# Moving the early pairs' routing prefix counts to another PSUM bank, with the routing steps and PE waits rescheduled around the move

A Trainium2 kernel in raw Bass, reviewed for correctness before it was run.

## The reference

~~~python
import numpy as np
import jax
import jax.numpy as jnp
def _softmax(x, axis=-1):
    return jax.nn.softmax(x, axis=axis)
def _gelu(x):
    return jax.nn.gelu(x, approximate=True)
def _silu(x):
    return jax.nn.silu(x)
def _sigmoid(x):
    return jax.nn.sigmoid(x)
def _layernorm(x, axis=-1, eps=1e-05):
    m = jnp.mean(x, axis=axis, keepdims=True)
    v = jnp.var(x, axis=axis, keepdims=True)
    return (x - m) / jnp.sqrt(v + eps)
def _scatter_add(tgt, idx, src, axis=0):
    return tgt.at[idx].add(src)
def _segment_sum(src, seg, n):
    return jax.ops.segment_sum(src, seg, n)
kernel_name = 'mk_seq_preln_d1_jaxref_r8_34f60e'
def setup_inputs(seed: int=0):
    np.random.seed(seed)
    _w = jnp.asarray
    def _L0_attn_setup():
        import jax, jax.numpy as jnp
        import numpy as np
        EPS = 1e-05
        NUM_HEADS = 16
        FEATURE_DIM = 16
        CHUNK = 64
        def _phi(x):
            f = x.shape[-1]
            return (x[..., :, None] * x[..., None, :]).reshape(*x.shape[:-1], f * f)
        key = jax.random.key(seed)
        ks = jax.random.split(key, 5)
        b, l, d = (4, 256, 128)
        h, f = (NUM_HEADS, FEATURE_DIM)
        hd = d // h
        scale = 0.02
        return {'hidden_states': jax.random.normal(ks[0], (b, l, d), jnp.float32), 'Wq': jax.random.normal(ks[1], (d, h * f), jnp.float32) * scale, 'Wk': jax.random.normal(ks[2], (d, h * f), jnp.float32) * scale, 'Wv': jax.random.normal(ks[3], (d, h * hd), jnp.float32) * scale, 'Wo': jax.random.normal(ks[4], (h * hd, d), jnp.float32) * scale}
    _L0_attn_in = _L0_attn_setup()
    def _L0_ffn_setup():
        import jax, jax.numpy as jnp
        import numpy as np
        B, S, D, E, K = (4, 256, 128, 8, 2)
        H = 4 * D
        key = jax.random.key(seed)
        ks = jax.random.split(key, 4)
        sc = lambda n: 1.0 / np.sqrt(n)
        return {'x': jax.random.normal(ks[0], (B, S, D), jnp.float32), 'gate_w': jax.random.normal(ks[1], (D, E), jnp.float32) * sc(D), 'gate_b': jnp.zeros((E,), jnp.float32), 'w1': jax.random.normal(ks[2], (E, D, H), jnp.float32) * sc(D), 'b1': jnp.zeros((E, H), jnp.float32), 'w2': jax.random.normal(ks[3], (E, H, D), jnp.float32) * sc(H), 'b2': jnp.zeros((E, D), jnp.float32)}
    _L0_ffn_in = _L0_ffn_setup()
    _d = {'L0_attn_hidden_states': _L0_attn_in['hidden_states'], 'L0_attn_Wq': _L0_attn_in['Wq'], 'L0_attn_Wk': _L0_attn_in['Wk'], 'L0_attn_Wv': _L0_attn_in['Wv'], 'L0_attn_Wo': _L0_attn_in['Wo'], 'L0_ffn_gate_w': _L0_ffn_in['gate_w'], 'L0_ffn_gate_b': _L0_ffn_in['gate_b'], 'L0_ffn_w1': _L0_ffn_in['w1'], 'L0_ffn_b1': _L0_ffn_in['b1'], 'L0_ffn_w2': _L0_ffn_in['w2'], 'L0_ffn_b2': _L0_ffn_in['b2']}
    _x0 = _d['L0_attn_hidden_states']
    _d['L0_attn_hidden_states'] = jax.random.normal(jax.random.fold_in(jax.random.key(seed), 1), (16, 256, 128), dtype=_x0.dtype)
    del _x0
    return _d
def reference(L0_attn_hidden_states, L0_attn_Wq, L0_attn_Wk, L0_attn_Wv, L0_attn_Wo, L0_ffn_gate_w, L0_ffn_gate_b, L0_ffn_w1, L0_ffn_b1, L0_ffn_w2, L0_ffn_b2):
    def _L0_attn_ref(hidden_states, Wq, Wk, Wv, Wo):
        import jax, jax.numpy as jnp
        import numpy as np
        EPS = 1e-05
        NUM_HEADS = 16
        FEATURE_DIM = 16
        CHUNK = 64
        def _phi(x):
            f = x.shape[-1]
            return (x[..., :, None] * x[..., None, :]).reshape(*x.shape[:-1], f * f)
        b, l, d = hidden_states.shape
        h, f = (NUM_HEADS, FEATURE_DIM)
        hd = d // h
        q = (hidden_states @ Wq).reshape(b, l, h, f).transpose(0, 2, 1, 3)
        k = (hidden_states @ Wk).reshape(b, l, h, f).transpose(0, 2, 1, 3)
        v = (hidden_states @ Wv).reshape(b, l, h, hd).transpose(0, 2, 1, 3)
        q = q * f ** (-0.5)
        n = l // CHUNK
        qc = q.reshape(b, h, n, CHUNK, f)
        kc = k.reshape(b, h, n, CHUNK, f)
        vc = v.reshape(b, h, n, CHUNK, hd)
        phi_q = _phi(qc)
        phi_k = _phi(kc)
        mask = jnp.tril(jnp.ones((CHUNK, CHUNK), dtype=q.dtype))
        def step(carry, inp):
            S, z = carry
            pq, pk, qi, ki, vi = inp
            inter_o = jnp.einsum('bhcf,bhfd->bhcd', pq, S)
            inter_z = jnp.einsum('bhcf,bhf->bhc', pq, z)
            A = jnp.einsum('bhcf,bhsf->bhcs', qi, ki) ** 2 * mask
            intra_o = jnp.einsum('bhcs,bhsd->bhcd', A, vi)
            intra_z = A.sum(-1)
            o = (inter_o + intra_o) / (inter_z + intra_z + EPS)[..., None]
            S = S + jnp.einsum('bhcf,bhcd->bhfd', pk, vi)
            z = z + pk.sum(2)
            return ((S, z), o)
        f2 = f * f
        S0 = jnp.zeros((b, h, f2, hd), q.dtype)
        z0 = jnp.zeros((b, h, f2), q.dtype)
        xs = (jnp.moveaxis(phi_q, 2, 0), jnp.moveaxis(phi_k, 2, 0), jnp.moveaxis(qc, 2, 0), jnp.moveaxis(kc, 2, 0), jnp.moveaxis(vc, 2, 0))
        _, o = jax.lax.scan(step, (S0, z0), xs)
        o = jnp.moveaxis(o, 0, 2).reshape(b, h, l, hd)
        o = o.transpose(0, 2, 1, 3).reshape(b, l, h * hd)
        return o @ Wo
    def _L0_ffn_ref(x, gate_w, gate_b, w1, b1, w2, b2):
        import jax, jax.numpy as jnp
        import numpy as np
        B, S, D, E, K = (4, 256, 128, 8, 2)
        H = 4 * D
        Bx, Sx, Dx = x.shape
        n_exp = w1.shape[0]
        logits = jnp.einsum('bsd,de->bse', x, gate_w) + gate_b
        scores = jax.nn.softmax(logits, axis=-1)
        topk_s, topk_i = jax.lax.top_k(scores, K)
        onehot = jax.nn.one_hot(topk_i, n_exp, dtype=scores.dtype)
        dispatch = jnp.einsum('bske,bsk->bse', onehot, topk_s)
        xf = x.reshape(-1, Dx)
        wf = dispatch.reshape(-1, n_exp)
        out = jnp.zeros_like(xf)
        for i in range(n_exp):
            wi = wf[:, i:i + 1]
            h = jax.nn.relu(xf * wi @ w1[i] + b1[i])
            y = h @ w2[i] + b2[i]
            out = jnp.where(wi > 0, y, out)
        return out.reshape(Bx, Sx, Dx)
    x = L0_attn_hidden_states
    x = x + _L0_attn_ref(_layernorm(x, axis=-1), L0_attn_Wq, L0_attn_Wk, L0_attn_Wv, L0_attn_Wo)
    x = x + _L0_ffn_ref(_layernorm(x, axis=-1), L0_ffn_gate_w, L0_ffn_gate_b, L0_ffn_w1, L0_ffn_b1, L0_ffn_w2, L0_ffn_b2)
    return x
_drawn_inputs = setup_inputs
def setup_inputs(seed=0):
    import zlib
    import numpy as np
    out = dict(_drawn_inputs(seed))
    spreads = {'L0_ffn_gate_b': (0.0, 0.1), 'L0_ffn_b1': (0.0, 0.1), 'L0_ffn_b2': (0.0, 0.1)}
    factors = {}
    for name, (base, spread) in spreads.items():
        noise = np.random.default_rng([zlib.crc32(name.encode()), seed]).standard_normal(out[name].shape)
        drawn = base * np.exp(spread * noise) if base else spread * noise
        out[name] = jnp.asarray(drawn.astype(out[name].dtype))
    for name, factor in factors.items():
        out[name] = (out[name] * factor).astype(out[name].dtype)
    return out
~~~

## The kernel before

This version passed the check below.

Parts that the change does not touch are left out, as marked.

~~~python
import math
import numpy as np
import concourse.bass as bass
from concourse import mybir
from contextlib import ExitStack
def after(engine, semaphore, count):
    if not (isinstance(count, int) and count <= 0):
        engine.wait_ge(semaphore, count)
def attention_moe_kernel(nc, x, Wq, Wk, Wv, Wo, gate_w, gate_b, w1, b1, w2, b2, out):
    fp32 = mybir.dt.float32
    bf16 = mybir.dt.bfloat16
    i32 = mybir.dt.int32
    ALU = mybir.AluOpType
    ACT = mybir.ActivationFunctionType
    AX = mybir.AxisListType
    NB, L, D = x.shape
    P = 128
    NTK = L // P
    H, F, HD = 16, 16, 8
    E, _, FF = w1.shape
    FC = FF // P
    TOK = NB * L
    LN_EPS = 1e-5
    ATT_EPS = 1e-5
    TINY = 1e-30
    Q_SCALE = float(F) ** -0.5
    HG = P // F
    NG = H // HG
    STRIP = 32
    SUB = 16
    GH = P // STRIP
    CH = P // 2
    NK = L // CH
    PLACE = [(c - 1) % NK for c in range(NK)]
    MEETS = [(0, L), (0, L - CH), (CH, L - CH), (2 * CH, L - CH)]
    UNITS = [[(0, 0), (0, 3), (0, 2)], [(0, 1), (1, 1)], [(1, 0), (1, 3), (1, 2)]]
    NU = len(UNITS)
    WIDTH = [sum(MEETS[c][1] - MEETS[c][0] for _, c in unit) for unit in UNITS]
    PAIR = 2
    NP = NB // PAIR
    PT = PAIR * NTK
    DE = D + E
    VW = D // 2 + E
    ROWW = D + 3
    MEAN, FACTOR, IDCOL = D, D + 1, D + 2
    SHIFT = MEAN
    REGION = TOK + P
    PADDED = 3
    NOWHERE = TOK
    TILES = TOK // P + E - 1
    EARLY = NP - 2
    WAVE = EARLY * PT - (E - 1)
    LENGTH = (WAVE, TILES - WAVE)
    PACK, BITS = 8, 3
    WORDS = -(-max(LENGTH) // PACK)
    WIDE = WORDS * PACK
    XR, W1, Y, XW, XWT, HT = 20, 6, 10, 3, 4, 3
    BEGUN = 8
    LAG = 2
    region = nc.dram_tensor("expert_rows", (E * REGION + P, ROWW), fp32, kind="Internal").ap()
    ctx = ExitStack()
    with ctx:
        def sb(name, shape, dt=fp32):
            return ctx.enter_context(nc.sbuf_tensor(name, shape, dt))
        def sem(name):
            return ctx.enter_context(nc.semaphore(name))
        wq_sb = sb("wq_sb", [P, H * F])
        wk_sb = sb("wk_sb", [P, H * F])
        wv_sb = sb("wv_sb", [P, 2, VW])
        wo_sb = sb("wo_sb", [P, DE])
        woT = sb("woT", [P, D])
        gw_sb = sb("gw_sb", [P, E])
# ... lines 73 to 83 left out
        ones = sb("ones", [P, P], bf16)
        minus_half = sb("minus_half", [P, PAIR, NTK])
        parity_i = sb("parity_i", [P, 1], i32)
        parity = sb("parity", [P, 2])
# ... lines 88 to 96 left out
        powers = sb("powers", [1, PACK])
        rows = sb("rows", [P, NB, NTK, ROWW])
        late_small = sb("late_small", [P, 448])
        stats1 = sb("stats1", [P, NB, NTK, 6])
        mv1 = sb("mv1", [P, NB, NTK, 2])
        ve1 = sb("ve1", [P, NB, NTK])
        rstd1 = sb("rstd1", [P, NB, NTK])
        std1 = sb("std1", [P, NB, NTK])
        shift1 = sb("shift1", [P, NB, NTK])
        xn = [sb(f"xn{i}", [P, NTK, D]) for i in range(2)]
        xnT = [sb(f"xnT{i}", [P, L]) for i in range(2)]
        q_sb = [sb(f"q_sb{i}", [P, NG * L]) for i in range(2)]
        k_sb = [sb(f"k_sb{i}", [P, NG, NK, 2, CH]) for i in range(2)]
        v_ext = [sb(f"v_ext{i}", [P, NK, H // 2, STRIP]) for i in range(2)]
        scores = [[sb(f"scores{u}{i}", [P, GH, WIDTH[u]]) for i in range(2 if u < 2 else 1)] for u in range(NU)]
        u_sb = sb("u_sb", [P, L // STRIP, NG, 2, SUB])
        o_sb = sb("o_sb", [P, L // STRIP, NG, 2, HD])
        oT = sb("oT", [P, L])
        stats2 = sb("stats2", [P, NB, NTK, 6])
        ve2 = sb("ve2", [P, NB, NTK])
        rstd2 = sb("rstd2", [P, NB, NTK])
        raw_x = sb("raw_x", [P, NB, NTK, E])
        logit_s = sb("logit_s", [P, PT, E])
        top = sb("top", [P, PT])
# ... lines 121 to 127 left out
        picked = sb("picked", [P, 2, PT, E])
        slot_i = sb("slot_i", [P, NB, NTK], i32)
        ntile_i = sb("ntile_i", [1, E], i32)
        below = sb("below", [1, E, E])
# ... lines 132 to 143 left out
        sc = ctx.enter_context(nc.psum_tensor("sc", [P, GH, 512], fp32))
        av, p5, p6, p7 = [ctx.enter_context(nc.psum_tensor(n, [P, 512], fp32)) for n in ("av", "p5", "p6", "p7")]
        values_in = [bank[:, 0:NK * VW].rearrange("p (c d) -> p c d", c=NK) for bank in (av, p5)]
        projected = [bank[:, 0:NTK * DE].rearrange("p (j d) -> p j d", j=NTK) for bank in (av, p5)]
        def output_bank(b):
            return projected[0 if b < NB - TAIL else 1]
        den, rden = [p7[:, 448 + 32 * i:480 + 32 * i].rearrange("p (n r) -> p n r", r=2) for i in range(2)]
        rstd_p = p7[:, 440:440 + PAIR * NTK].rearrange("p (b j) -> p b j", b=PAIR)
        class Small:
            def __init__(self, bank, at):
                def place(*shape):
                    nonlocal at
                    n = math.prod(shape)
                    ap, at = bank[:, at:at + n], at + n
                    axes = " ".join(f"a{i}" for i in range(len(shape)))
                    return ap.rearrange(f"p ({axes}) -> p {axes}", **{f"a{i}": v for i, v in enumerate(shape) if i})
                self.raw = [place(PAIR, NTK, E) for _ in range(2)]
                self.scaled = place(PT, E)
                self.logit = place(PT, E)
                self.rank = place(PT, E)
                n = PT * E * E
                self.gap = place(PT, E, E)
                at -= n
                self.rsum = bank[:, at:at + PT]
                at += PT
                self.score, self.key, self.place = [
                    bank[:, at + PT * E * i:at + PT * E * (i + 1)].rearrange("p (j e) -> p j e", j=PT) for i in range(3)]
                at += 3 * PT * E
                self.taken = bank[:, at:at + 2 * PT].rearrange("p (n j) -> p n j", n=2)
                at += 2 * PT
                self.factor = bank[:, at:at + PT].rearrange("p (b j) -> p b j", b=PAIR)
        smalls = [Small(p7, 32), Small(late_small, 32)]
        def small(k):
            return smalls[0 if k < EARLY else 1]
        def counted(k):
            bank, at = (p6, 0) if k < EARLY else (p7, NTK * DE)
            return bank[:, at:at + (PT + 1) * E]
        first_k = [p5[:, 0:L], av[:, 0:L]]
        first_q = [p6[:, 0:L], av[:, L:2 * L]]
        turned, centred, gated = p7[:, 0:D], p7[:, D:DE], p7[:, DE:DE + E]
        second_half = p7[:, L:2 * L]
        gate_w_at = wv_sb[:, 0, D // 2:VW]
        up_bank = [[sc[:, 0, :], sc[:, 1, :]], [sc[:, 2, :], sc[:, 3, :]]]
        xw_bank = p6[:, :]
        down_bank = [av[:, :], p5[:, :]]
        wk_in = sem("wk_in")
        wq_in = sem("wq_in")
        wo_in = sem("wo_in")
        wv_in = sem("wv_in")
        gate_in = sem("gate_in")
        bias_in = sem("bias_in")
        moe_w = sem("moe_w")
        pads_in = [sem(f"pads_in{i}") for i in range(REGION // (PADDED * P) + 1)]
        pool_const = sem("pool_const")
        pool_step = sem("pool_step")
        dve_const = sem("dve_const")
        gate_step = sem("gate_step")
        gate_made = sem("gate_made")
        x_in = [sem(f"x_in{b}") for b in range(NB)]
        ln1_step = sem("ln1_step")
        ln1_stats = sem("ln1_stats")
# ... lines 205 to 212 left out
        tn_done = sem("tn_done")
        xnT_ready = sem("xnT_ready")
        q_done = sem("q_done")
        k_done = sem("k_done")
# ... lines 217 to 219 left out
        half_k_ready = [sem(f"half_k_ready{r}") for r in range(2)]
        q_ready = sem("q_ready")
        k_ready = [sem(f"k_ready{r}") for r in range(2)]
        v_done = sem("v_done")
# ... lines 224 to 243 left out
        prefix_done = sem("prefix_done")
        counts_read = sem("counts_read")
        place_step = sem("place_step")
        slots_ready = sem("slots_ready")
# ... lines 248 to 259 left out
        b1_done = sem("b1_done")
        b1_ready = sem("b1_ready")
        down_done = sem("down_done")
        y_begun = sem("y_begun")
# ... lines 264 to 266 left out
        MOE_WEIGHTS = 3 * 16
        CORE, LATE, TAIL, LOGITS, CHOICE, SEND = 1, 2, 3, 4, 5, 6
        PERIODS = range(CORE + 1, NB - 1)
        A, B, C, Z = range(NB - 4, NB)
        LAST = NP - 1
        def values(b):
            return values_in[min(b, 1)]
        def of(p, lag):
            return p - lag if 0 <= p - lag < NB else None
        def pair_of(p, lag):
            return (p - lag) // PAIR if 0 <= p - lag < NB and (p - lag) % PAIR == 0 else None
        def ln1_count(b):
            return b + 1 if b < PAIR else b // PAIR + PAIR
        def ln1_stats_count(b):
            return ln1_count(b) if b < 3 * PAIR else b - 1
        def of_pair(t, k):
            return t[:, PAIR * k:PAIR * k + PAIR]
        def flat(ap):
            return ap.rearrange("p b j -> p (b j)")
# ... lines 286 to 312 left out
        def _(sp):
# ... lines 314 to 350 left out
            for t in range(2):
                load_w1(t, e[t])
            sp.wait_ge(rows_out[0], 16 * EARLY * PT)
            for t in range(WAVE):
                load_rows(t, row[t])
# ... lines 356 to 360 left out
            LEAD, SOME = 4, 4
# ... lines 362 to 365 left out
            for padded in pads_in:
                sp.wait_ge(padded, 16)
            sp.wait_ge(rows_out[1], 16 * (NP - EARLY) * PT)
            for t in range(WAVE, TILES):
                for n in range(WAVE if t == WAVE else t + LEAD - 1, min(t + LEAD, TILES)):
# ... lines 371 to 380 left out
        def _(act):
# ... lines 382 to 393 left out
            def copy_xnT(b):
                act.wait_ge(tn_done, b + 1)
                after(act, v_done, b - 1)
                nc.scalar.copy(xnT[b % 2][:, :], p6[:, 0:L]).then_inc(xnT_ready, 1)
            def copy_q(b):
                act.wait_ge(q_done, b + 1)
                after(act, scored, NU * (b - 1))
                nc.scalar.copy(q_sb[b % 2][:, :], p6[:, :]).then_inc(q_ready, 1)
            def part_k(b):
                act.wait_ge(k_done, b + 1)
# ... lines 404 to 406 left out
            def normalise_x(b):
                act.wait_ge(x_scaled, b // PAIR - 1)
                act.wait_ge(tn_done, b - 1)
                for j in range(NTK):
# ... lines 411 to 434 left out
            act.wait_ge(tn_done, 3)
            nc.scalar.copy(xnT[0][:, :], second_half).then_inc(xnT_ready, 1)
            act.wait_ge(ones_set, 1)
            place_v(0)
# ... lines 439 to 461 left out
            act.wait_ge(b1_done, 1)
            nc.scalar.copy(b1_sb[:, :], p6[:, 0:E * FC]).then_inc(b1_ready, 1)
            part_k(Z)
            square(C, 1)
# ... lines 466 to 494 left out
            normalise(2)
            act.wait_ge(b1_ready, 1)
            for t in range(TILES):
                relu_low(t, e[t])
# ... lines 499 to 507 left out
        def _(pool):
# ... lines 509 to 534 left out
            def norm2_root(k):
                pool.wait_ge(ln2_stats, PAIR * k + PAIR)
                nc.gpsimd.tensor_scalar_add(of_pair(ve2, k), of_pair(rows, k)[:, :, :, FACTOR],
                                            LN_EPS).then_inc(ln2_var, 1)
                pool.wait_ge(ln2_var, k + 1)
                nc.gpsimd.tensor_tensor(of_pair(rstd2, k), of_pair(ve2, k), minus_half[:, :, :],
                                        ALU.pow).then_inc(ln2_rstd, 1)
            def scatter(b, parts=range(NTK)):
                pool.wait_ge(slots_ready, b // PAIR + 1)
                if b % PAIR == 0 and 0 in parts:
                    reach = [min(-(-PT * P * k // (PADDED * P)), REGION // (PADDED * P)) for k in (b // PAIR, b // PAIR + 1)]
                    for i in range(*reach):
                        pool.wait_ge(pads_in[i], 16)
                for j in parts:
                    nc.gpsimd.indirect_dma_start(
                        out=region, out_offset=bass.IndirectOffsetOnAxis(ap=slot_i[:, b, j:j + 1], axis=0),
                        in_=rows[:, b, j, :], in_offset=None).then_inc(rows_out[b // (PAIR * EARLY)], 16)
            norm1_root(0, slice(0, 1))
            nc.gpsimd.memset(v_ext[0][:, :, :, :], 0.0).then_inc(v_blank, 1)
# ... lines 554 to 623 left out
        def _(dve):
# ... lines 625 to 659 left out
            def norm1_scales(b):
                dve.wait_ge(ln1_rstd, ln1_count(b))
                at = slice(b, b + PAIR)
                nc.vector.tensor_copy(rstd_p, rstd1[:, at, :]).then_inc(ln1_copied, 1)
                dve.wait_ge(ln1_copied, b // PAIR - 1)
                nc.vector.scalar_tensor_tensor(out=shift1[:, at, :], in0=mv1[:, at, :, 0], scalar=-1.0, in1=rstd_p,
                                               op0=ALU.mult, op1=ALU.mult).then_inc(x_scaled, 1)
# ... lines 667 to 738 left out
            def route_ahead(k):
# ... lines 740 to 744 left out
                then(5, nc.vector.tensor_tensor(ahead[:, :, :, :], t.gap,
                                                ties[:, :, :].unsqueeze(1).broadcast_to([P, PT, E, E]), ALU.is_ge))
            def route_best(k):
                def then(n, ins):
                    logits_then(k, n, ins)
# ... lines 750 to 769 left out
            def route_onehot(k):
# ... lines 771 to 774 left out
                nc.vector.tensor_tensor(picked[:, 0, :, :], onehot[:, PT:2 * PT, :], small(k).score, ALU.mult)
            def route_place(k):
                dve.wait_ge(prefix_done, k + 1)
                nc.vector.tensor_tensor(small(k).place, counted(k)[:, 0:PT * E].rearrange("p (j e) -> p j e", j=PT),
                                        shared(base[:, :]), ALU.add).then_inc(place_step, 1)
                dve.wait_ge(place_step, 4 * k + 1)
                nc.vector.tensor_tensor(base[:, :], base[:, :], counted(k)[:, PT * E:(PT + 1) * E],
                                        ALU.add).then_inc(counts_read, 1)
            def place_then(k, n, ins):
                ins.then_inc(place_step, 1)
# ... lines 785 to 790 left out
            def route_rows(k):
                def then(n, ins):
                    place_then(k, n, ins)
                factor = small(k).factor
                then(4, nc.vector.tensor_tensor(factor, small(k).taken[:, 0, :].rearrange("p (b j) -> p b j", b=PAIR),
                                                of_pair(rstd2, k), ALU.mult))
                nc.vector.scalar_tensor_tensor(out=of_pair(rows, k)[:, :, :, SHIFT], in0=of_pair(rows, k)[:, :, :, MEAN],
# ... lines 798 to 802 left out
            def tabled(ins):
                ts[0] += 1
                ins.then_inc(table_step, 1)
                dve.wait_ge(table_step, ts[0])
            def table_parts(bank):
                at, parts = 0, []
                for shape in ((E,), (E,), (E,), (E + 1,), (WIDE,), (WIDE, E), (WIDE,), (WORDS, PACK), (WORDS,), (WIDE,)):
                    n = math.prod(shape)
                    ap = bank[0:1, at:at + n]
                    parts.append(ap if len(shape) == 1 else ap.rearrange("p (a b) -> p a b", b=shape[1]))
                    at += n
                return parts
            def over_tiles(ap):
                return ap.unsqueeze(1).broadcast_to([1, WIDE, E])
            def whole(lacking):
                return (P - 1 if lacking else 0) / P - 0.5 + 0.5 / P
            def first_counts(parts):
                ntile, step = parts[0:2]
                dve.wait_ge(counts_read, EARLY)
                dve.wait_ge(q_ready, NB)
                dve.wait_ge(b1_ready, 1)
                tabled(nc.vector.tensor_scalar(ntile_i[:, :], base[0:1, :], 1.0 / P, REGION / P + whole(False),
                                               ALU.mult, ALU.add))
                tabled(nc.vector.tensor_copy(ntile, ntile_i[:, :]))
                nc.vector.tensor_scalar(step, ntile, -float(P), float(REGION), ALU.mult, ALU.add)
            def second_counts(parts):
                ntile, step = parts[0:2]
                dve.wait_ge(counts_read, NP)
                tabled(nc.vector.scalar_tensor_tensor(out=ntile_i[:, :], in0=base[0:1, :], scalar=1.0 / P,
                                                      in1=less[:, :], op0=ALU.mult, op1=ALU.add))
# ... lines 833 to 846 left out
            def tiles_packed(parts):
                tile_e, skipped, skip, weighted = parts[4:8]
                nc.vector.reduce_sum(skip, skipped, AX.X)
                tabled(nc.vector.scalar_tensor_tensor(
                    out=weighted, in0=tile_e.rearrange("p (n k) -> p n k", n=WORDS), scalar=float(E - 1),
                    in1=powers[:, :].unsqueeze(1).broadcast_to([1, WORDS, PACK]), op0=ALU.min, op1=ALU.mult))
            def table_done(parts, w, at):
                skip, weighted, packed, t_row = parts[6:10]
                nc.vector.reduce_sum(packed, weighted, AX.X)
                tabled(nc.vector.tensor_tensor(t_row, skip, at[:, :], ALU.add))
                nc.vector.tensor_scalar(row_i[w][:, :], t_row, float(E * REGION), None, ALU.min)
                nc.vector.tensor_copy(expert_i[w][:, :], packed).then_inc(table_ready[w], 1)
            def first_left(parts):
                cum, had, first_b, more = parts[2], parts[3], parts[4][:, 0:1], parts[6][:, 0:E]
                rest = REGION / P + whole(True)
                tabled(nc.vector.tensor_scalar(upto_w[:, 1:E + 1], cum, float(WAVE), None, ALU.min))
                tabled(nc.vector.scalar_tensor_tensor(out=had[:, 0:E], in0=cum, scalar=float(WAVE), in1=upto_w[:, 0:E],
                                                      op0=ALU.min, op1=ALU.subtract))
                nc.vector.memset(had[:, E:E + 1], 0.0)
                nc.vector.tensor_scalar(first_b, had[:, 0:1], float(P), None, ALU.mult)
# ... lines 867 to 874 left out
            dve.wait_ge(k_ready[0], 1)
            half_queries(1, q_done, q_ready)
            dve.wait_ge(gate_step, 2)
            nc.vector.tensor_copy(xnT[1][:, :], second_half).then_inc(xnT_ready, 1)
            nc.vector.tensor_copy(woT[:, :], turned).then_inc(gate_made, 1)
            half_keys(1, k_ready[0], k_ready[1])
            norm1_apply(2)
            dve.wait_ge(v_blank, 2)
            for i in range(2):
                for r in range(2):
                    last = nc.vector.memset(v_ext[i][CH * r:CH * (r + 1), :, :, SUB * r + HD:SUB * r + HD + 1], 1.0)
            last.then_inc(ones_set, 1)
            dve.wait_ge(gate_step, 3)
            nc.vector.tensor_copy(wo_sb[:, D:DE], gated).then_inc(gate_made, 1)
            part_k(1)
            dve.wait_ge(q_done, 2)
            nc.vector.tensor_copy(q_sb[1][:, :], p6[:, :]).then_inc(q_ready, 1)
            norm1_stats((4, 5), ln1_count(4))
            gate_x(0)
            norm1_apply(3)
            for k in range(PACK):
                nc.vector.memset(powers[:, k:k + 1], float(E ** k))
            nc.vector.memset(upto_w[:, 0:1], 0.0)
            nc.vector.memset(onehot[:, :, :], 0.0)
            dve.wait_ge(pool_step, 6)
            nc.vector.tensor_scalar(upto[:, :, :], ties[0:1, :, :].rearrange("p a b -> p b a"), 0.0, None, ALU.is_gt)
            nc.vector.tensor_scalar(tile_row[:, :], tile_i[:, :], float(P), None, ALU.mult)
            first, second = table_parts(p6), table_parts(p7)
            for p in PERIODS:
                new, core, late, tail, nxt = of(p, 0), of(p, CORE), of(p, LATE), of(p, TAIL), of(p, -1)
                logits, choice = pair_of(p, LOGITS), pair_of(p, CHOICE)
                gate_x(core)
                if tail is not None:
                    residual(tail)
                    norm2_stats(tail)
                if new is not None:
                    part_k(new)
                if pair_of(p, -2) is not None:
                    norm1_scales(p + 2)
                if p + 4 < NB:
                    norm1_stats((p + 4,), ln1_stats_count(p + 4))
                if choice is not None:
                    route_sum(choice)
                    route_score(choice)
                    route_onehot(choice)
                    route_place(choice)
                if late is not None:
                    spread(late)
                    divide(late)
                if choice is not None:
                    route_taken(choice)
                    route_rows(choice)
                if logits is not None:
                    if logits == 0:
                        dve.wait_ge(bias_in, 16)
                    route_logits(logits)
                    route_ahead(logits)
                    route_best(logits)
            gate_x(C)
            residual(A)
            norm2_stats(A)
            part_k(Z)
            route_sum(LAST - 2)
            route_score(LAST - 2)
            route_onehot(LAST - 2)
            route_place(LAST - 2)
            route_taken(LAST - 2)
            route_rows(LAST - 2)
            spread(B)
            divide(B)
            gate_x(Z)
            first_counts(first)
            tiles_before(first)
            tiles_passed(first)
            tiles_packed(first)
            table_done(first, 0, tile_row)
            residual(B)
            norm2_stats(B)
            spread(C)
            divide(C)
            first_left(first)
            residual(C)
            norm2_stats(C)
            e = experts(dve, 0)
            spread(Z)
            divide(Z)
            def relu_high(t, e):
                dve.wait_ge(up_done, t + 1)
                after(dve, down_done, t - HT + 1)
                for c in range(FC // 2, FC):
                    at = (c - FC // 2) * P
# ... lines 966 to 974 left out
            def end_y(t):
                dve.wait_ge(down_done, t + 1)
                if t < BEGUN:
                    dve.wait_ge(y_early, t + 1)
                else:
                    dve.wait_ge(y_begun, t - BEGUN + 1)
                nc.vector.tensor_tensor(y_sb[t % Y][:, :], down_bank[t % 2][:, 0:D], y_sb[t % Y][:, :],
                                        ALU.add).then_inc(y_ready, 1)
            def late_piece(t):
                if t == 0:
                    route_logits(LAST - 1)
                if t == 1:
                    residual(Z)
                    norm2_stats(Z)
                    route_ahead(LAST - 1)
                    route_best(LAST - 1)
                if t == 2:
                    route_sum(LAST - 1)
# ... lines 993 to 996 left out
                if t == 4:
                    route_place(LAST - 1)
                    route_taken(LAST - 1)
                    route_rows(LAST - 1)
                if t == 5:
                    dve.wait_ge(slots_ready, LAST)
                    route_ahead(LAST)
                    route_best(LAST)
                if t == 6:
                    route_sum(LAST)
                    route_score(LAST)
                    route_onehot(LAST)
                if t == 7:
                    route_place(LAST)
                    route_taken(LAST)
                    route_rows(LAST)
# ... lines 1013 to 1021 left out
            for t in range(TILES):
                if not alone(t):
                    relu_high(t, e[t])
                if t >= LAG:
                    end_y(t - LAG)
                if t >= BEGUN:
                    begin_y(t, e[t])
                late_piece(t)
                if t == WAVE - 3:
                    e = e + experts(dve, 1)
            for t in range(TILES - LAG, TILES):
                end_y(t)
        @block.tensor
        def _(pe):
            def mm(o, l, r, start=True, stop=True):
                return nc.tensor.matmul(o, lhsT=l, rhs=r, start=start, stop=stop)
            def transpose(o, i):
                return nc.tensor.transpose(o, i, ident[:, :])
            def pieces(u):
                at = 0
                for g, c in UNITS[u]:
                    lo, hi = MEETS[c]
                    yield g, c, lo, hi, slice(at, at + hi - lo)
                    at += hi - lo
            def score(b, u):
                if b == 0 and u == 0:
                    pe.wait_ge(half_q_ready, 1)
                    pe.wait_ge(half_k_ready[0], 1)
                    pe.wait_ge(half_k_ready[1], 1)
                if u == (1 if b == 0 else 0):
                    pe.wait_ge(q_ready, b + 1)
                    pe.wait_ge(k_ready[0], b + 1)
                    pe.wait_ge(k_ready[1], b + 1)
                after(pe, squared, NU * b + u)
                for g, c, lo, hi, at in pieces(u):
                    for n in range(GH):
                        strip = slice(STRIP * n, STRIP * (n + 1))
                        last = mm(sc[:, n, at], k_sb[b % 2][strip, g, PLACE[c], :, :].rearrange("p r t -> p (r t)"),
                                  q_sb[b % 2][strip, g * L + lo:g * L + hi])
                last.then_inc(scored, 1)
            def weigh_piece(b, u, g, c, lo, hi, at):
                for n in range(GH):
                    ins = mm(av[STRIP * n:STRIP * (n + 1), g * L + lo:g * L + hi],
                             v_ext[b % 2][:, PLACE[c], GH * g + n, :], unit(b, u)[:, n, at], start=c == 0, stop=c == 1)
                return ins
            both = list(pieces(1))
            def weigh_first(b):
                pe.wait_ge(v_ready, b + 1)
                if b == 0:
                    pe.wait_ge(raw_ready, 1)
                after(pe, u_ready, b)
                after(pe, x2_ready, min(b, NB - TAIL))
                pe.wait_ge(masked, NU * b + 1)
                for piece in pieces(0):
                    weigh_piece(b, 0, *piece)
                pe.wait_ge(masked, NU * b + 2)
                weigh_piece(b, 1, *both[0])
            def weigh_second(b):
                pe.wait_ge(masked, NU * b + 3)
                for piece in pieces(2):
                    weigh_piece(b, 2, *piece)
                weigh_piece(b, 1, *both[1]).then_inc(av_done, 1)
            def transpose_xn(b, out):
                pe.wait_ge(xn_ready, b + 1)
                for j in range(NTK):
                    last = transpose(out[:, j * P:(j + 1) * P], xn[b % 2][:, j, :])
                last.then_inc(tn_done, 1)
            def project_q(b):
                pe.wait_ge(xnT_ready, b + 1)
                if b == PAIR:
                    pe.wait_ge(q_ready, b)
                after(pe, counts_read, (b - 1 - CHOICE) // PAIR + 1)
                for g in range(NG):
                    last = mm(p6[:, g * L:(g + 1) * L], wq_sb[:, g * P:(g + 1) * P], xnT[b % 2][:, :])
                last.then_inc(q_done, 1)
            def project_k(b):
                if b == 1:
                    pe.wait_ge(xnT_ready, b + 1)
                    pe.wait_ge(half_k_ready[1], 1)
                else:
                    pe.wait_ge(raw_ready, b)
                for g in range(NG):
                    last = mm(p5[:, g * L:(g + 1) * L], wk_sb[:, g * P:(g + 1) * P], xnT[b % 2][:, :])
                last.then_inc(k_done, 1)
            def project_half(out, weight, h, done):
                mm(out, weight[:, h * P:(h + 1) * P], xnT[0][:, :]).then_inc(done, 1)
            def project_v(b):
                pe.wait_ge(k_ready[1], b + 1)
                if b == 0:
                    pe.wait_ge(q_ready, 1)
                    pe.wait_ge(gate_made, 1)
                    pe.wait_ge(wv_in, 16)
                for c in range(NK):
                    for r in range(2):
                        last = mm(values(b)[CH * r:CH * (r + 1), c, :], xnT[b % 2][:, c * CH:(c + 1) * CH], wv_sb[:, r, :])
                last.then_inc(v_done, 1)
            def project_o(b):
                pe.wait_ge(oT_ready, b + 1)
                after(pe, x2_ready, b)
                if b >= NB - TAIL:
                    pe.wait_ge(raw_ready, NB)
                if b == 0:
                    pe.wait_ge(gate_made, 3)
                for j in range(NTK):
                    last = mm(output_bank(b)[:, j, :], oT[:, j * P:(j + 1) * P], wo_sb[:, :])
                last.then_inc(wo_done, 1)
            def prefix(k):
                pe.wait_ge(onehot_ready, k + 1)
                if k < EARLY:
                    pe.wait_ge(xnT_ready, min(PAIR * k + CHOICE + 2, NB))
                    pe.wait_ge(q_ready, min(PAIR * k + CHOICE + 1, NB))
                if k == EARLY - 1:
                    pe.wait_ge(b1_ready, 1)
                mm(counted(k), before[:, :], onehot[:, PT:2 * PT + 1, :], stop=False)
                for n in range(1, PT + 1):
                    last = mm(counted(k), ones[:, :], onehot[:, PT - n:2 * PT + 1 - n, :], start=False, stop=n == PT)
                last.then_inc(prefix_done, 1)
            def centre_gate():
                pe.wait_ge(gate_in, 16)
                mm(centred, centre[:, :], gw_sb[:, :]).then_inc(gate_step, 1)
            def turn_output():
                pe.wait_ge(wo_in, 16)
                pe.wait_ge(gate_made, 1)
                transpose(turned, wo_sb[:, 0:D]).then_inc(gate_step, 1)
            def gate_output():
                pe.wait_ge(gate_made, 2)
                mm(gated, woT[:, :], gate_w_at).then_inc(gate_step, 1)
            def stay_busy(n, bank):
                for _ in range(n):
                    mm(bank, ones[:, :], ones[:, :].unsqueeze(1).broadcast_to([P, 4, P]))
            pe.wait_ge(pool_step, 1)
            stay_busy(6, sc[:, 0, :])
            pe.wait_ge(dve_const, 2)
            centre_gate()
            stay_busy(4, sc[:, 0, :])
            transpose_xn(0, p6)
            stay_busy(1, sc[:, 0, :])
            pe.wait_ge(wk_in, 16)
            pe.wait_ge(xnT_ready, 1)
            project_half(first_k[0], wk_sb, 0, half_k)
            pe.wait_ge(wq_in, 16)
# ... lines 1163 to 1168 left out
            project_k(1)
            gate_output()
            score(0, 1)
            project_v(0)
            project_q(1)
            pe.wait_ge(gate_made, 3)
            transpose_xn(2, second_half)
            score(0, 2)
            project_v(1)
            project_q(2)
            for p in PERIODS:
                new, core, late, tail, nxt = of(p, 0), of(p, CORE), of(p, LATE), of(p, TAIL), of(p, -1)
                choice = pair_of(p, CHOICE)
                score(core, 0)
                if tail is not None:
                    project_o(tail)
                if nxt is not None:
                    pe.wait_ge(q_ready, nxt)
                    transpose_xn(nxt, p6)
                if new is not None:
                    project_k(new)
                score(core, 1)
                weigh_first(late)
                weigh_second(late)
                if choice is not None:
                    prefix(choice)
                score(core, 2)
                if new is not None:
                    project_v(new)
                if nxt is not None:
                    project_q(nxt)
            score(C, 0)
            project_o(A)
            pe.wait_ge(moe_w, MOE_WEIGHTS)
            pe.wait_ge(q_ready, NB)
            nc.tensor.transpose(p6[:, 0:E * FC], b1_rows[:, :], ident[0:E * FC, 0:E * FC]).then_inc(b1_done, 1)
            project_k(Z)
            score(C, 1)
            weigh_first(B)
            weigh_second(B)
            prefix(LAST - 2)
            score(C, 2)
            project_v(Z)
            weigh_first(C)
            score(Z, 0)
            project_o(B)
            weigh_second(C)
            score(Z, 1)
            score(Z, 2)
            weigh_first(Z)
            project_o(C)
            weigh_second(Z)
            def transpose_xw(t):
                pe.wait_ge(xw_ready, t + 1)
                after(pe, xwT_ready, t)
                transpose(xw_bank[:, 0:P], xw[t % XW][:, :]).then_inc(xwt_done, 1)
            def go_up(t):
                pe.wait_ge(w1_in[t % W1], 16 * (t // W1 + 1))
                pe.wait_ge(xwT_ready, t + 1)
                if t == 0:
                    pe.wait_ge(squared, NU * NB)
                after(pe, hT_low, t - 1)
                after(pe, hT_high, halves(t - 1))
                for c in range(FC):
                    at = (c % (FC // 2)) * P
# ... lines 1234 to 1236 left out
            def go_down(t, e):
                pe.wait_ge(hT_low, t + 1)
                after(pe, hT_high, halves(t + 1))
                after(pe, y_ready, t - 1)
                if t == 0:
                    pe.wait_ge(u_ready, NB)
# ... lines 1243 to 1252 left out
            for t in range(TILES):
# ... lines 1254 to 1260 left out
                if t == 4:
                    prefix(LAST - 1)
                if t >= LAG:
                    go_down(t - LAG, e[t - LAG])
                if t == 7:
                    prefix(LAST)
            for t in range(TILES - LAG, TILES):
                go_down(t, e[t])
_INS = ['L0_attn_hidden_states', 'L0_attn_Wq', 'L0_attn_Wk', 'L0_attn_Wv', 'L0_attn_Wo', 'L0_ffn_gate_w',
        'L0_ffn_gate_b', 'L0_ffn_w1', 'L0_ffn_b1', 'L0_ffn_w2', 'L0_ffn_b2']
def kernel(**inputs):
# ... lines 1272 to 1278 left out
    D, H, HD, GH = 128, 16, 8, 4
# ... lines 1280 to 1282 left out
    for name in _INS:
        a = _np.ascontiguousarray(laid[name])
        arrays[f"in_{name}"] = a
        args.append(nc.dram_tensor(f"in_{name}", a.shape, _mybir.dt.from_np(a.dtype), kind="ExternalInput").ap())
    shape = inputs[_INS[0]].shape
    args.append(nc.dram_tensor("out_0", shape, _mybir.dt.float32, kind="ExternalOutput").ap())
# ... lines 1289 to 1292 left out
~~~

## The change

The prefix counts of the first `EARLY` pairs move out of `p6`, which the xn transposes and the query projections use, into columns 320 to 359 of `p7`. `prefix` and `project_q` then no longer have to wait for one another's use of `p6`, and those waits are removed. `route_best` moves to the period in which the choice is made. `route_place` moves behind `spread` and `divide`, so that the prefix matmuls on PE run beside that DVE work. Waits in `score` that earlier PE waits already imply are dropped.

~~~diff
--- before.py
+++ after.py
@@ -175,10 +175,10 @@
         smalls = [Small(p7, 32), Small(late_small, 32)]
         def small(k):
             return smalls[0 if k < EARLY else 1]
         def counted(k):
-            bank, at = (p6, 0) if k < EARLY else (p7, NTK * DE)
-            return bank[:, at:at + (PT + 1) * E]
+            at = 320 if k < EARLY else NTK * DE
+            return p7[:, at:at + (PT + 1) * E]
         first_k = [p5[:, 0:L], av[:, 0:L]]
         first_q = [p6[:, 0:L], av[:, L:2 * L]]
         turned, centred, gated = p7[:, 0:D], p7[:, D:DE], p7[:, DE:DE + E]
         second_half = p7[:, L:2 * L]
@@ -903,8 +903,10 @@
             for p in PERIODS:
                 new, core, late, tail, nxt = of(p, 0), of(p, CORE), of(p, LATE), of(p, TAIL), of(p, -1)
                 logits, choice = pair_of(p, LOGITS), pair_of(p, CHOICE)
                 gate_x(core)
+                if choice is not None:
+                    route_best(choice)
                 if tail is not None:
                     residual(tail)
                     norm2_stats(tail)
                 if new is not None:
@@ -916,22 +918,22 @@
                 if choice is not None:
                     route_sum(choice)
                     route_score(choice)
                     route_onehot(choice)
-                    route_place(choice)
                 if late is not None:
                     spread(late)
                     divide(late)
                 if choice is not None:
+                    route_place(choice)
                     route_taken(choice)
                     route_rows(choice)
                 if logits is not None:
                     if logits == 0:
                         dve.wait_ge(bias_in, 16)
                     route_logits(logits)
                     route_ahead(logits)
-                    route_best(logits)
             gate_x(C)
+            route_best(LAST - 2)
             residual(A)
             norm2_stats(A)
             part_k(Z)
             route_sum(LAST - 2)
@@ -1047,9 +1049,9 @@
                 if b == 0 and u == 0:
                     pe.wait_ge(half_q_ready, 1)
                     pe.wait_ge(half_k_ready[0], 1)
                     pe.wait_ge(half_k_ready[1], 1)
-                if u == (1 if b == 0 else 0):
+                if b < PAIR and u == 1 - b:
                     pe.wait_ge(q_ready, b + 1)
                     pe.wait_ge(k_ready[0], b + 1)
                     pe.wait_ge(k_ready[1], b + 1)
                 after(pe, squared, NU * b + u)
@@ -1089,9 +1091,8 @@
             def project_q(b):
                 pe.wait_ge(xnT_ready, b + 1)
                 if b == PAIR:
                     pe.wait_ge(q_ready, b)
-                after(pe, counts_read, (b - 1 - CHOICE) // PAIR + 1)
                 for g in range(NG):
                     last = mm(p6[:, g * L:(g + 1) * L], wq_sb[:, g * P:(g + 1) * P], xnT[b % 2][:, :])
                 last.then_inc(q_done, 1)
             def project_k(b):
@@ -1126,13 +1127,8 @@
                     last = mm(output_bank(b)[:, j, :], oT[:, j * P:(j + 1) * P], wo_sb[:, :])
                 last.then_inc(wo_done, 1)
             def prefix(k):
                 pe.wait_ge(onehot_ready, k + 1)
-                if k < EARLY:
-                    pe.wait_ge(xnT_ready, min(PAIR * k + CHOICE + 2, NB))
-                    pe.wait_ge(q_ready, min(PAIR * k + CHOICE + 1, NB))
-                if k == EARLY - 1:
-                    pe.wait_ge(b1_ready, 1)
                 mm(counted(k), before[:, :], onehot[:, PT:2 * PT + 1, :], stop=False)
                 for n in range(1, PT + 1):
                     last = mm(counted(k), ones[:, :], onehot[:, PT - n:2 * PT + 1 - n, :], start=False, stop=n == PT)
                 last.then_inc(prefix_done, 1)
@@ -1189,13 +1185,13 @@
                     project_k(new)
                 score(core, 1)
                 weigh_first(late)
                 weigh_second(late)
-                if choice is not None:
-                    prefix(choice)
                 score(core, 2)
                 if new is not None:
                     project_v(new)
+                if choice is not None:
+                    prefix(choice)
                 if nxt is not None:
                     project_q(nxt)
             score(C, 0)
             project_o(A)
~~~

## The check

The check is the build for the chip, then a run in the instruction-level simulator with its race detector on. The run must end, and the outputs must be finite and agree with the reference within bounds. The ways it can end:

A. it passes
B. a data race: two accesses to the same memory (SBUF, PSUM or DRAM) that nothing orders, a PSUM bank conflict among them
C. a semaphore race: a wait that different increments can meet, or an increment or clear that is not ordered with a wait and can change what the wait sees
D. deadlock or hang: instructions wait on each other for ever, whether the build finds the cycle, the simulator stops, or the run times out
E. NaN or inf turns up in an output or on the way
F. wrong values: finite, but they differ from the reference by more than the check allows
G. a read of memory that was never written or still holds another tile's data, or an access out of bounds
H. the build refuses the kernel: no space, an operand or instruction that the hardware rules do not allow, or a check of the builder such as low-precision accumulation
I. the chip stops the program with an error

## The review, before the run

**Layout of `p7`.** With PT = 4 and E = 8, `counted` is 40 columns, 320:360. `Small(p7, 32)` places `raw` at 32:96, `scaled`, `logit` and `rank` up to 192, and `gap` at 192:448. Over the dead gap lie `rsum` 192:196, `score`/`key`/`place` 196:292, `taken` 292:300 and `factor` 300:304. `rstd_p` is 440:444, and `den`/`rden` are 448:512.

Of these, the new range shares bytes only with `gap`. `gap` is written in even periods (LOGITS = 4), while the counts are written and read in odd periods (CHOICE = 5). DVE waits for `prefix_done` before the next `gap`, and `prefix(k+1)` waits for a later `onehot_ready`. The bytes are ordered.

**The bank.** During PERIODS the old `p7` was DVE scratch in the visible code. Now PE writes it in `prefix(choice)`, whose only remaining wait is `pe.wait_ge(onehot_ready, k + 1)`. The Trainium skill's PSUM page says that two engines in one bank and quadrant collide even at disjoint columns. The question is therefore what DVE does in `p7` between `onehot_ready` and its wait for `prefix_done`.

- `route_onehot` ends with `nc.vector.tensor_tensor(picked[:, 0, :, :], onehot[:, PT:2 * PT, :], small(k).score, ALU.mult)`. For k < 6 this reads `p7` 196:228. The line carries no increment and reads `onehot`, so the signal to PE presumably sits on the earlier write of `onehot`.
- `spread(late)` and `divide(late)` now come before `route_place`. Their bodies are hidden, but `den` and `rden`, evidently the attention denominators, live in `p7`. On PE, `weigh_second(late)` raises `av_done`, then `score(core, 2)`, `project_v(new)` and `prefix(choice)` follow. No visible PE wait there depends on `divide`, so PE can write 320:360 while DVE works in 448:512.

The old text called `route_place` directly after `route_onehot`, so DVE stood at `prefix_done`, and the counts were in `p6` anyway. The late pairs stay clean because their `Small` is in SBUF (`late_small`).

Other lines of this kernel treat the bank as the unit of ordering. `pe.wait_ge(gate_made, 3)` before `transpose_xn(2, second_half)` guards DVE's read of columns 136:144 against a PE write to 256:512. `dve.wait_ge(gate_step, 2)` stands before a copy from `second_half`, though the columns then being written are 0:128. These waits have no byte-level reason, which suggests the check enforces the bank rule.

**Dropped waits in `score`.** For core b ≥ 2, the previous period already waited for `q_ready` ≥ b+1 (`pe.wait_ge(q_ready, nxt)`) and for `k_ready[1]` ≥ b+1 (`project_v`). `project_v` overwrites `p5` on `k_ready[1]` alone, so that semaphore must already cover `k_ready[0]`. b = 1 waits at u = 0. Z is covered by `pe.wait_ge(q_ready, NB)` and `project_v(Z)`. Safe.

**`p6` without the counts.** `project_q` still waits for `xnT_ready`, and the transpose waits for `q_ready`. `first_counts` still waits for `q_ready` and `b1_ready` before reusing the bank. Safe.

**Counts.** Logits, ahead and best keep their order per pair: best(k) at p = 2k+5, logits(k+1) at p = 2k+6. Pair 5 gets its logits at p = 14 and its best after the loop. There are eight prefixes for eight `route_place` calls. Safe.

**Deadlock.** `prefix` needs the one-hot, which DVE produces before `spread`. `spread` needs `av_done`, which PE raises before `prefix`. No visible cycle. A hidden ACT or Pool step that awaits the later `route_best` is a small risk.

**Numerics, shapes, uninitialised reads.** The matmul operands are unchanged. The first matmul has start set and covers all 40 columns, and no other accumulation group is open in `p7`. Safe.

The least trusted place is PE's `prefix(choice)` in `p7` against DVE's `picked` product and `divide(late)`.

Chances: A 9%, B 82%, C 1%, D 3%, E 1%, F 2%, G 1%, H 0.5%, I 0.5%.

Forecast: B

## The result

The version failed with a data race.

~~~text
PsumBankConflict: PSUM bank conflict (core 0): PE WRITE(p7) and the earlier DVE READ(p7) both use PSUM bank 7, partitions 0-31, and nothing orders them: the earlier instruction is DVE instruction #152 and engine PE is only synchronized with DVE instructions through #151. Two engines may not access one 2048-byte PSUM bank within the same 32-partition quadrant at the same time, reads included and whether or not their bytes overlap (here partitions 0-127 on DVE and 0-127 on PE): the bank is one single-ported RAM per partition and the hardware does not arbitrate. On trn2 the NEFF runs to completion and NRT reports TRAINIUM_NC_ERROR_TYPE_PSUM_COLLISION (NRT_EXEC_COMPLETED_WITH_ERR, code 1004), a colliding read can return corrupted data and a colliding Activation or DVE write is mostly dropped; measured for every pairing of a PE write, an Activation read or write and a DVE read or write in one block, clean across quadrants and across banks. Order the two with a semaphore wait, or put them on different banks. (neuron-cc's scheduler fences such pairs, in a pass concourse does not run; Tile serializes the accesses to each PSUM bank.)
Prior Instruction I-3157 : DVE TensorTensor wait:S[onehot_ready]>=1 out=[dt.float32@picked_set:[[64, 128], [1, 32]]] in=[dt.bfloat16@onehot_set+32:[[72, 128], [1, 32]], dt.float32@p7_set+196:[[512, 128], [1, 32]]] op=AluOpType.mult 
Current Instruction I-5531 :  PE Matmult wait:S[onehot_ready]>=1 out=[dt.float32@p7_set+320:[[512, 128], [1, 40]]] in=[dt.bfloat16@onehot_set+32:[[72, 128], [1, 40]], dt.bfloat16@before_set:[[128, 128], [1, 128]]] start_tensor_calc=True stop_tensor_calc=False tile_size=(128, 128) tile_position=(0, 0) 
~~~

## The repair

A later version passed the same check. Against the failing version:

~~~diff
--- before.py
+++ after.py
@@ -170,20 +170,20 @@
                     bank[:, at + PT * E * i:at + PT * E * (i + 1)].rearrange("p (j e) -> p j e", j=PT) for i in range(3)]
                 at += 3 * PT * E
                 self.taken = bank[:, at:at + 2 * PT].rearrange("p (n j) -> p n j", n=2)
                 at += 2 * PT
                 self.factor = bank[:, at:at + PT].rearrange("p (b j) -> p b j", b=PAIR)
         smalls = [Small(p7, 32), Small(late_small, 32)]
         def small(k):
             return smalls[0 if k < EARLY else 1]
         def counted(k):
-            at = 320 if k < EARLY else NTK * DE
-            return p7[:, at:at + (PT + 1) * E]
+            bank, at = (av, NTK * DE) if k < EARLY - 1 else (p6, 0) if k < EARLY else (p7, NTK * DE)
+            return bank[:, at:at + (PT + 1) * E]
         first_k = [p5[:, 0:L], av[:, 0:L]]
         first_q = [p6[:, 0:L], av[:, L:2 * L]]
         turned, centred, gated = p7[:, 0:D], p7[:, D:DE], p7[:, DE:DE + E]
         second_half = p7[:, L:2 * L]
         gate_w_at = wv_sb[:, 0, D // 2:VW]
         up_bank = [[sc[:, 0, :], sc[:, 1, :]], [sc[:, 2, :], sc[:, 3, :]]]
         xw_bank = p6[:, :]
         down_bank = [av[:, :], p5[:, :]]
         wk_in = sem("wk_in")
@@ -1113,27 +1113,33 @@
                     pe.wait_ge(gate_made, 1)
                     pe.wait_ge(wv_in, 16)
                 for c in range(NK):
                     for r in range(2):
                         last = mm(values(b)[CH * r:CH * (r + 1), c, :], xnT[b % 2][:, c * CH:(c + 1) * CH], wv_sb[:, r, :])
                 last.then_inc(v_done, 1)
             def project_o(b):
                 pe.wait_ge(oT_ready, b + 1)
                 after(pe, x2_ready, b)
+                after(pe, counts_read, min((b + TAIL - 1 - CHOICE) // PAIR + 1, EARLY - 1))
                 if b >= NB - TAIL:
                     pe.wait_ge(raw_ready, NB)
                 if b == 0:
                     pe.wait_ge(gate_made, 3)
                 for j in range(NTK):
                     last = mm(output_bank(b)[:, j, :], oT[:, j * P:(j + 1) * P], wo_sb[:, :])
                 last.then_inc(wo_done, 1)
             def prefix(k):
                 pe.wait_ge(onehot_ready, k + 1)
+                if k < EARLY - 1:
+                    pe.wait_ge(u_ready, PAIR * k + CHOICE - LATE + 1)
+                if k == EARLY - 1:
+                    pe.wait_ge(q_ready, NB)
+                    pe.wait_ge(b1_ready, 1)
                 mm(counted(k), before[:, :], onehot[:, PT:2 * PT + 1, :], stop=False)
                 for n in range(1, PT + 1):
                     last = mm(counted(k), ones[:, :], onehot[:, PT - n:2 * PT + 1 - n, :], start=False, stop=n == PT)
                 last.then_inc(prefix_done, 1)
             def centre_gate():
                 pe.wait_ge(gate_in, 16)
                 mm(centred, centre[:, :], gw_sb[:, :]).then_inc(gate_step, 1)
             def turn_output():
                 pe.wait_ge(wo_in, 16)
~~~

## Which parts matter

Each of these was run through the same check:

- only the part of the repair at lines 179 to 180 (from `at = 320 if k < EARLY else NTK * DE`) of the failing version: failed with a data race ("PsumBankConflict: PSUM bank conflict (core 0): PE WRITE(av) and the earlier DVE READ(av) both use PSUM bank 4, partitions 0-31, and nothing orders them: the earlier instruction is DVE instruction #153 and engine PE is only synchronized with DVE instructions through #151. Two engines may not access one 2048-byte PSUM bank within the same 32-partition quadrant at the same time, reads included and whether or not their bytes overlap (here partitions 0-127 on DVE and 0-127 on PE): the bank is one single-ported RAM per partition and the hardware does not arbit")
- only the part of the repair at lines 1122 to 1122 (from `if b >= NB - TAIL:`) of the failing version: failed with a data race, as before
- only the part of the repair at lines 1131 to 1131 (from `mm(counted(k), before[:, :], onehot[:, PT:2 * PT + 1, :], stop=False)`) of the failing version: failed with a data race ("PsumBankConflict: PSUM bank conflict (core 0): PE WRITE(p7) and the earlier DVE WRITE(p7) both use PSUM bank 7, partitions 0-31, and nothing orders them: the earlier instruction is DVE instruction #154 and engine PE is only synchronized with DVE instructions through #153. Two engines may not access one 2048-byte PSUM bank within the same 32-partition quadrant at the same time, reads included and whether or not their bytes overlap (here partitions 0-127 on DVE and 0-127 on PE): the bank is one single-ported RAM per partition and the hardware does not arbi")
- the repair without its part at lines 179 to 180 (from `at = 320 if k < EARLY else NTK * DE`) of the failing version: failed with a data race ("PsumBankConflict: PSUM bank conflict (core 0): PE WRITE(p7) and the earlier DVE WRITE(p7) both use PSUM bank 7, partitions 0-31, and nothing orders them: the earlier instruction is DVE instruction #154 and engine PE is only synchronized with DVE instructions through #153. Two engines may not access one 2048-byte PSUM bank within the same 32-partition quadrant at the same time, reads included and whether or not their bytes overlap (here partitions 0-127 on DVE and 0-127 on PE): the bank is one single-ported RAM per partition and the hardware does not arbi")
- the repair without its part at lines 1122 to 1122 (from `if b >= NB - TAIL:`) of the failing version: failed with a data race ("PsumBankConflict: PSUM bank conflict (core 0): PE WRITE(av) and the earlier DVE READ(av) both use PSUM bank 4, partitions 0-31, and nothing orders them: the earlier instruction is DVE instruction #159 and engine PE is only synchronized with DVE instructions through #157. Two engines may not access one 2048-byte PSUM bank within the same 32-partition quadrant at the same time, reads included and whether or not their bytes overlap (here partitions 0-127 on DVE and 0-127 on PE): the bank is one single-ported RAM per partition and the hardware does not arbit")
- the repair without its part at lines 1131 to 1131 (from `mm(counted(k), before[:, :], onehot[:, PT:2 * PT + 1, :], stop=False)`) of the failing version: failed with a data race ("PsumBankConflict: PSUM bank conflict (core 0): PE WRITE(av) and the earlier DVE READ(av) both use PSUM bank 4, partitions 0-31, and nothing orders them: the earlier instruction is DVE instruction #153 and engine PE is only synchronized with DVE instructions through #151. Two engines may not access one 2048-byte PSUM bank within the same 32-partition quadrant at the same time, reads included and whether or not their bytes overlap (here partitions 0-127 on DVE and 0-127 on PE): the bank is one single-ported RAM per partition and the hardware does not arbit")

## Why

**The fault.** `counted` was moved into `p7` by `at = 320 if k < EARLY else NTK * DE` and `return p7[:, at:at + (PT + 1) * E]`. For the early pairs `p7` is also DVE's routing scratch. The columns that the tool names are disjoint, but the bank is the same.

The message gives the order of events. The PE instruction waits for `S[onehot_ready]>=1` and writes `p7_set+320`, 40 columns wide, so it is the first matmul of `prefix(0)`. The DVE instruction is the last line of `route_onehot`. It multiplies `onehot` by `small(k).score`, read at `p7_set+196`, into `picked`.

That product itself waits for `onehot_ready`, so the increment belongs to an earlier DVE write, and PE is "only synchronized with DVE instructions through #151". The product is #152. Nothing stops PE from writing bank 7 while #152 reads it. In the version before, `counted(0)` lay in `p6`, so the same overlap in time touched two banks.

**A second conflict behind the first.** With only the new waits in `prefix`, and the counts still in `p7`, PE is ordered behind DVE through #153. The check then reports a DVE write of `p7`, #154. In code order `spread(late)` and `divide(late)` follow `route_onehot`, so #153 fits `spread`, which raises `u_ready`, and #154 fits `divide`. Their bodies are left out, so this is a reading of the order.

**The repair.** It has three parts, and the runs show that all three are needed.

- `counted` puts the counts of k < EARLY - 1 into `av` at 272:312 and those of k = EARLY - 1 back into `p6`. Without this part the run fails on `p7`, #154.
- `prefix` waits with `pe.wait_ge(u_ready, PAIR * k + CHOICE - LATE + 1)`. For k = 0 that is 4, the count once `spread(3)` is done, and 3 is the `late` of period 5. Without the wait, nothing orders PE's write of `av` against DVE instruction #153, which reads it.
- `project_o` waits on `counts_read`. In period 6, `project_o(3)` is the first PE write to `av` after `prefix(0)`, and the count works out to (3 + 3 - 1 - 5) // 2 + 1 = 1. Without it the check reports a DVE read of `av`, #159. That fits the reads of `counted` in `route_place`; the message as printed does not name the PE instruction.

This is a cure: the move takes the counts out of the bank of the conflicts reported in `p7`, and semaphores order those reported in `av`.

The move of `route_place` behind `divide` stays, and the new wait depends on it: with `route_place` ahead of `spread`, DVE would wait for `prefix_done` before it raised the `u_ready` that `prefix` needs. After the loop, `route_place(LAST - 2)` still precedes `spread(B)`. That explains why k = 5 goes to `p6`, with waits for `q_ready` and `b1_ready` (not run in `av`).

**Not involved.** The moved `route_best`, the dropped waits in `score` and the wait dropped from `project_q` all stand in the version that passed.

**Not settled.** The check stops at its first conflict, so the full list in the failing version is unknown. Moving only the `picked` product was not run; the conflict at #154 suggests that it would not be enough.

## On a chip

It could do harm on a chip: the skill's "PSUM — Partial Sum Buffer" page reports, as measured on trn2, that a TensorE write and a VectorE access in one bank and quadrant at once raise `PSUM_COLLISION` even at disjoint columns, and that colliding reads mostly get wrong data and colliding VectorE writes are mostly dropped. Here that would strike `picked` and, if #154 is `divide`, the attention denominators. Whether the two instructions would meet in time on hardware was not run.

## The review in hindsight

The forecast was right, and it named the pair that the tool reports: "this reads `p7` 196:228", set against a PE write ordered only by `onehot_ready`. The step that decided it was to go on from clean bytes to the bank, and to ask what DVE does in `p7` between the increment of `onehot_ready` and its own wait for `prefix_done`. The second suspicion, `divide(late)`, fits the run with only the new `prefix` waits, which stops at a DVE write of `p7`.

One supporting step was weak. The review says of two waits that they "have no byte-level reason". For `dve.wait_ge(gate_step, 2)` that does not hold: two lines later `nc.vector.tensor_copy(woT[:, :], turned)` reads what the transpose signalled by `gate_step` wrote. The wait may also cover the transposes into `second_half`, since no `tn_done` wait stands there in the lines shown. It was poor evidence that the check enforces the bank rule; the skill's rule carries the argument without it.

## What to carry to other kernels

When a PSUM result moves to another bank, list every access by other engines to the new bank, at any column, that no wait orders before the new writer's first write or after the last read of its result. An increment on a DVE instruction covers DVE's instructions up to the one that carries it; a read of the bank one instruction later is not ordered by it. Check both ends of the new use: the earlier users of the bank before the first write, and the next access from another engine after the last read. Here the new bank needed a wait at each end, and leaving out either one failed.
